# A change to a kernel

A Trainium2 kernel in raw Bass. Each change is traced through the code before it is run; then its result is given, and at the end why.

## The inputs

The reference program's inputs, by name, type and shape:

~~~text
L0_attn_x: float32 [1, 2048, 128]
L0_attn_w_down_q: float32 [64, 128]
L0_attn_w_down_kv: float32 [64, 128]
L0_attn_w_up_q: float32 [1024, 64]
L0_attn_w_up_k: float32 [1024, 64]
L0_attn_w_up_v: float32 [1024, 64]
L0_attn_w_out: float32 [128, 1024]
L0_attn_ln_scale: float32 [128]
L0_attn_ln_bias: float32 [128]
L0_ffn_Wg: float32 [16, 128]
L0_ffn_W1: float32 [16, 128, 128]
L0_ffn_b1: float32 [16, 128]
L0_ffn_W2: float32 [16, 128, 128]
L0_ffn_b2: float32 [16, 128]
L0_ffn_W3: float32 [16, 128, 128]
L0_ffn_b3: float32 [16, 128]
L1_attn_W_dkv: float32 [128, 32]
L1_attn_W_uk: float32 [32, 512]
L1_attn_W_uv: float32 [32, 512]
L1_attn_W_dq: float32 [128, 64]
L1_attn_W_uq: float32 [64, 512]
L1_attn_W_qr: float32 [64, 256]
L1_attn_W_kr: float32 [128, 32]
L1_attn_W_out: float32 [512, 128]
L1_attn_idx_wq: float32 [128, 256]
L1_attn_idx_wk: float32 [128, 64]
L1_attn_idx_w: float32 [4]
L1_attn_raw_delta: float32 [16]
L1_ffn_t_emb: float32 [4, 128]
L1_ffn_sw1: float32 [128, 256]
L1_ffn_sb1: float32 [256]
L1_ffn_sw3: float32 [128, 256]
L1_ffn_sb3: float32 [256]
L1_ffn_sw2: float32 [256, 128]
L1_ffn_sb2: float32 [128]
L1_ffn_w1: float32 [8, 128, 128]
L1_ffn_b1: float32 [8, 128]
L1_ffn_w2: float32 [8, 128, 128]
L1_ffn_b2: float32 [8, 128]
~~~

## The kernel

This version passes the check below. Parts that the changes do not touch are left out, as marked.

~~~python
import math
from contextlib import ExitStack
import numpy as np
import concourse.bass as bass
from concourse import mybir
F32 = mybir.dt.float32
F16 = mybir.dt.float16
BF16 = mybir.dt.bfloat16
U16 = mybir.dt.uint16
U32 = mybir.dt.uint32
ALU = mybir.AluOpType
ACT = mybir.ActivationFunctionType
AX = mybir.AxisListType
P = 128
T = 2048
NT = T // P
D = 128
CH = 512
NCH = T // CH
# ... lines 20 to 28 left out
H1 = 8
DH1 = 64
CKV = 32
CQ = 64
ROPE1 = 32
HALF1 = ROPE1 // 2
NIDX = 4
KTS = 96
LW = 64
FAR = KTS - LW
# ... lines 39 to 44 left out
        self.eng, self.sem, self.n = eng, sem, 0
    def mark(self, ins):
        ins.then_inc(self.sem, 1)
        self.n += 1
    def wait(self):
        self.eng.wait_ge(self.sem, self.n)
    def link(self, ins):
        self.mark(ins)
        self.wait()
# ... lines 54 to 61 left out
def layer_norm(dve, own, src, dst, work, var_ready, std_ready, k, normed=None):
# ... lines 63 to 72 left out
        ins = dve.tensor_scalar(dst[:, i, :], src[:, i, :], mv[:, i, 0:1], rstd[:, i:i + 1], ALU.subtract, ALU.mult)
# ... lines 74 to 82 left out
def allocators(nc, ctx):
    return (lambda n, s, d: ctx.enter_context(nc.sbuf_tensor(n, s, d)),
            lambda n, s, d: ctx.enter_context(nc.psum_tensor(n, s, d)),
            lambda n: ctx.enter_context(nc.semaphore(n)))
# ... lines 87 to 91 left out
        sb, ps, sem = allocators(nc, ctx)
        xh = sb("xh", [P, NT, D], F32)
        hT = sb("hT", [P, T], F32)
        scale = sb("ln_scale", [P, 1], F32)
# ... lines 96 to 106 left out
        var0, std0, own_sem = sem("var0"), sem("std0"), sem("dve_own0")
        scaled, xh_ready, hT_bank, hT_ready, lat_bank, hi_ready, lat_ready, ones, first_low = (
            sem(n) for n in ("scaled", "xh_ready", "hT_bank", "hT_ready", "lat_bank_full", "lat_hi_ready", "lat_ready",
                             "ones", "first_low"))
# ... lines 111 to 117 left out
            def _(sp):
                rows = dram["x"].rearrange("(t p) d -> p t d", p=P)
                for c in range(NCH):
                    sp.dma_start(x[:, 4 * c:4 * c + 4, :], rows[:, 4 * c:4 * c + 4, :]).then_inc(x_in[c], 16)
                for dst, src in ((ident, "ident"), (scale, "ln_scale"), (bias, "ln_bias"), (wdq, "wdq"),
                                 (wdkv, "wdkv")):
                    sp.dma_start(dst[:], dram[src]).then_inc(small_in, 16)
                for i, w in enumerate(WEIGHTS):
                    cols = slice(0, first_heads(w))
                    sp.dma_start(keep["stage"][i][:, cols], dram[w][:, cols]).then_inc(first_in, 16)
                sp.dma_start(keep["cos"][:], dram["cos0"]).then_inc(keep["rope_in"], 16)
                sp.dma_start(keep["sin"][:], dram["sin0"]).then_inc(keep["rope_in"], 16)
                for i, w in enumerate(WEIGHTS):
                    cols = slice(first_heads(w), keep[w].shape[1])
                    sp.dma_start(keep["stage"][i][:, cols], dram[w][:, cols]).then_inc(keep["w_in"], 16)
                sp.dma_start(keep["w_out"][:], dram["w_out"]).then_inc(keep["head_w_in"], 16)
                sp.dma_start(keep["ident16"][:], dram["ident16"]).then_inc(keep["head_w_in"], 16)
            @block.scalar
            def _(act):
                for k in range(2):
                    act.wait_ge(var0, k + 1)
                    act.activation(std[:], var[:], ACT.Sqrt).then_inc(std0, 1)
                act.wait_ge(scaled, 1)
                for i in range(NT):
                    ins = act.activation(xh[:, i, :], x[:, i, :], ACT.Identity, bias=shift[:, i:i + 1],
                                         scale=inner[:, i:i + 1])
                    if i % 4 == 3:
                        ins.then_inc(xh_ready, 1)
                act.wait_ge(first_in, len(WEIGHTS) * 16)
                for i, w in enumerate(WEIGHTS):
                    cols = slice(0, first_heads(w))
                    act.activation(keep[w][:, cols], keep["stage"][i][:, cols], ACT.Copy).then_inc(first_high, 1)
                for n in range(len(products)):
                    act.wait_ge(lat_bank, n + 1)
                    act.activation(halves(n)[0], bank[n % 4][:], ACT.Copy).then_inc(hi_ready, 1)
# ... lines 153 to 187 left out
            def _(pool):
                for m in range(2):
                    pool.memset(keep["v"][m][:, :, DH0:DH0 + 1], 1.0).then_inc(ones, 1)
                pool.wait_ge(ones, 2)
                for m in range(2):
                    pool.memset(keep["k_b"][m][LAT0:LAT0 + 1, :], 1.0).then_inc(ones, 1)
                pool.wait_ge(ones, 4)
                pool.wait_ge(scaled, 1)
                for i, w in enumerate(WEIGHTS):
                    cols = slice(0, first_heads(w))
                    pool.wait_ge(first_high, i + 1)
                    pool.tensor_tensor(keep[w][0:LAT0, cols], keep["stage"][i][0:LAT0, cols], keep[w][0:LAT0, cols],
                                       ALU.subtract).then_inc(first_low, 1)
                pool.wait_ge(first_low, len(WEIGHTS))
            @block.tensor
            def _(pe):
                pe.wait_ge(small_in, 5 * 16)
                def turn(c):
                    if c >= 2:
                        pe.wait_ge(hT_ready, c - 1)
                    pe.wait_ge(xh_ready, c + 1)
                    for j in range(4):
                        ins = pe.transpose(turned[c % 2][:, j * P:(j + 1) * P], xh[:, 4 * c + j, :], ident[:])
                    ins.then_inc(hT_bank, 1)
                for c in range(NCH):
                    turn(c)
                for n, (kind, c) in enumerate(products):
                    if n >= 4:
                        pe.wait_ge(lat_ready, n - 3)
                    pe.wait_ge(hT_ready, c + 1)
                    pe.matmul(bank[n % 4][:], (wdkv if kind == "kv" else wdq)[:], hT[:, c * CH:(c + 1) * CH], start=True,
                              stop=True).then_inc(lat_bank, 1)
# ... lines 220 to 226 left out
SLOTS = 5
WIDE = 3
# ... lines 229 to 259 left out
        sb, ps, sem = allocators(nc, ctx)
# ... lines 261 to 387 left out
                            dve.tensor_tensor(term[r % 2][:], bank, keep["cos"][:, cols], ALU.mult
                                              ).then_inc(aux_free, 1)
                        else:
                            dve.tensor_tensor(bank, bank, keep["sin"][:, cols], ALU.mult).then_inc(rope_turned, 1)
# ... lines 392 to 548 left out
        sb, _, sem = allocators(nc, ctx)
        keep = {"ident": ident, "ident16": sb("ident16", [P, P], F16)}
# ... lines 551 to 585 left out
DOWN_LAG = 3
def layer0_experts(nc, dram, x, ident):
    with ExitStack() as ctx:
        sb, ps, sem = allocators(nc, ctx)
# ... lines 590 to 602 left out
        total = sb("gate_total", [P, NT], F32)
# ... lines 604 to 614 left out
        work = norm_work(sb, "1")
# ... lines 616 to 638 left out
        with nc.Block() as block:
            @block.sync
            def _(sp):
                for dst, src in ((wg, "wg"), (b2, "e0_b2"), (iota, "iota")):
                    sp.dma_start(dst[:], dram[src]).then_inc(small_in, 16)
                def load(e, m):
                    for j, n in enumerate(("e0_w1", "e0_w3", "e0_w2")):
                        sp.dma_start(w[m][:, j, :], dram[n][bass.ds(e, 1), :, :].rearrange("a d i -> (a d) i")
                                     ).then_inc(w_in[m], 16)
                    sp.dma_start(b13[m][:], dram["e0_b13"][bass.ds(e, 1), :, :].rearrange("a i j -> (a i) j")
                                 ).then_inc(w_in[m], 16)
                def expert(e, m, ahead):
                    if not known(e, RING0):
                        sp.wait_ge(down_full, (e - RING0 + 1) * NCH)
                    load(e, m)
                every_expert(sp, expert)
# ... lines 655 to 735 left out
                def mark(mask, n, count):
                    places = iota[:, 0:n].unsqueeze(1).broadcast_to([P, NT, n])
                    for k in range(count):
                        own.link(dve.tensor_tensor(hit[:, :, 0:n] if k else mask, places,
                                                   atf[:, :, k:k + 1].broadcast_to([P, NT, n]), ALU.is_equal))
                        if k:
                            own.link(dve.tensor_tensor(mask, mask, hit[:, :, 0:n], ALU.add))
# ... lines 743 to 793 left out
            def _(pe):
# ... lines 795 to 833 left out
                def expert(e, m, ahead):
                    pe.wait_ge(w_lo_ready, e + 1)
                    for c in range(NCH):
# ... lines 837 to 847 left out
                        if not known(n, DOWN_LAG):
                            before = (c - DOWN_LAG) % NCH
# ... lines 850 to 854 left out
KW = CKV + ROPE1
QW = 2 * ROPE1 + CKV
NQ = H1 * ROPE1
GROUP = 16
NG = P // GROUP
HALF = NG // 2
WIN = 2 * P
# ... lines 862 to 867 stand in the diff
    own.mark(eng.tensor_tensor(turned, mu, cos, ALU.mult))
    lo, hi = slice(0, HALF1), slice(HALF1, ROPE1)
    last = lambda ap, cols: ap[(slice(None),) * (ap.ndim - 1) + (cols,)]
    own.mark(eng.tensor_tensor(last(swapped, lo), last(mu, hi), last(sin, lo), ALU.mult))
    own.mark(eng.tensor_tensor(last(swapped, hi), last(mu, lo), last(sin, hi), ALU.mult))
    own.wait()
    return eng.tensor_tensor(dst, turned, swapped, ALU.add)
def projections1(nc, dram, x, ident, keep):
    with ExitStack() as ctx:
        sb, ps, sem = allocators(nc, ctx)
# ... lines 878 to 883 left out
        wo = sb("a1_wo", [DH1, H1, D], F32)
        wqq = sb("wqq", [CQ, H1 * CKV + NQ], F32)
# ... lines 886 to 901 stand in the diff
             "u_ready", "ln_ready", "near_ready", "hi_ready", "low_free", "mu_ready"))
        rows, QN, near, nout, qi, ki_hi, ki_lo = (
            keep[n] for n in ("rows", "queries", "near_keys", "nout", "qi", "ki_hi", "ki_lo"))
        loads = [(wkvr, "wkvr"), (wdq, "a1_wdq"), (wuq, "wuq"), (wuk, "wuk"), (wqq[:, H1 * CKV:], "wqr"),
                 (wuv, "wuv"), (wo, "a1_wo"), (widxq, "widxq"), (widxk, "widxk"), (keep["idx_w"], "idx_w"),
# ... lines 907 to 924 stand in the diff
            def _(sp):
                for dst, src in loads:
                    sp.dma_start(dst if isinstance(dst, bass.AP) else dst[:], dram[src]).then_inc(w_in, 16)
# ... lines 928 to 937 stand in the diff
                    copies = {
# ... lines 939 to 953 left out
                    kv = src[:].rearrange("p (t k) -> p t k", k=KW)
                    act.wait_ge(full, n + 1)
                    for out, in_ in copies[kind]():
                        ins = act.activation(out, in_, ACT.Copy, scale=SCALE1 if kind == "wqq" else 1.0)
                    ins.then_inc(hi_ready if kind in ("ki", "qi") else free, 1)
                for n, job in enumerate(jobs):
                    if job[0] in ("ki", "qi") or job in free_no:
                        drain(n)
                    for k in begin.get(job, []):
# ... lines 963 to 974 stand in the diff
                layer_norm(dve, own, x, xn, work, var, std, 0, normed)
                dve.memset(near[:, 0:P], 0.0).then_inc(near_ready, 1)
                def new_keys():
                    dve.wait_ge(mu_ready, 1)
# ... lines 979 to 986 stand in the diff
                        cols = slice(i * CH, (i + 1) * CH)
                        dve.wait_ge(hi_ready, hi_no[kind, i])
                        dve.tensor_tensor(ki_lo[:, cols], src[0:DH1, :], ki_hi[0:DH1, cols], ALU.subtract
                                          ).then_inc(low_free, 1)
                    elif kind == "qi":
                        low = qi[DH1:, i // NCH, (i % NCH) * CH:(i % NCH + 1) * CH]
                        dve.wait_ge(hi_ready, hi_no[kind, i])
                        dve.tensor_tensor(low, src[DH1:, :], low, ALU.subtract).then_inc(low_free, 1)
                    elif kind == "q" and i % 2:
                        dve.wait_ge(full, n + 1)
                        dve.tensor_copy(QN[:, i, :, ROPE1:ROPE1 + CKV],
                                        src[:, 0:H1 * CKV].rearrange("p (h c) -> p h c", h=H1))
                        dve.tensor_copy(QN[:, i, :, 0:ROPE1], src[:, H1 * CKV:].rearrange("p (h r) -> p h r", h=H1)
# ... lines 1000 to 1015 stand in the diff
                    kind, i = jobs[n]
                    b = bank[n % 4]
                    before = jobs[n - 4] if n >= 4 else None
                    if before in free_no:
                        pe.wait_ge(free, free_no[before])
                    if before in low_no:
                        pe.wait_ge(low_free, low_no[before])
# ... lines 1023 to 1043 left out
                    elif kind == "nout":
                        for h in range(4):
                            ins = mm(b[0:CKV, h * D:(h + 1) * D], wuv[:, 4 * i + h, :], wo[:, 4 * i + h, :])
                    else:
# ... lines 1048 to 1053 stand in the diff
                    if n == NCH:
                        pe.wait_ge(w_in, len(loads) * 16)
                        pe.wait_ge(free, NCH)
                    if (kind, i) == ("q", 0):
                        pe.wait_ge(free, free_no["wqq", 0])
# ... lines 1059 to 1097 stand in the diff
    j = slot - A_SLOT
    group = lambda kind, j: [(kind, j // NG, j % NG)] if 0 <= j < NT * NG else []
    before = [w[1:] for w in ranking.get(slot - 1, []) if w[0] == "idx"]
# ... lines 1101 to 1103 left out
    work = [("relu", *w) for w in before]
# ... lines 1105 to 1109 left out
    work += [("q", t + 1, Q_SLOTS.index(j % NG))] if j % NG in Q_SLOTS and 0 <= t < NT - 1 else []
    work += group("den", j - 4) + group("norm", j - 5)
# ... lines 1112 to 1121 stand in the diff
    with ExitStack() as ctx:
        sb, ps, sem = allocators(nc, ctx)
        rows, QN, near, nout, qi, ki_hi, ki_lo, mask = (
            keep[n] for n in ("rows", "queries", "near_keys", "nout", "qi", "ki_hi", "ki_lo", "mask"))
        index = [sb(f"index{i}", [P, T], F32) for i in range(2)]
# ... lines 1127 to 1137 stand in the diff
        probsT = sb("a1_probsT", [P, 3, NG, P], F32)
        biggest = sb("biggest", [P, NG], F32)
        den = sb("a1_den", [P, NG], F32)
        ctxT = sb("ctxT", [CKV, H1, P], F32)
        score = [ps(f"a1_score{i}", [P, CH], F32) for i in range(3)]
# ... lines 1143 to 1155 stand in the diff
        TURNS = ("q", "far", "p", "y")
        order = [w for w in schedule if w[0] in TURNS]
# ... lines 1158 to 1182 stand in the diff
                        pool.indirect_dma_start(far[m][:, i, :], None, keep["table"],
                                                bass.IndirectOffsetOnAxis(ap=placeT[t % PLACES][:, i:i + 1], axis=0)
                                                ).then_inc(far_in[m][i // 16], 16)
            @block.scalar
            def _(act):
                def empty_turn(kind, t, i):
                    n = turn_no[kind, t, i]
                    src = turn[n % 2]
                    act.wait_ge(turn_full, n)
                    if kind == "q":
                        if t >= 2:
                            act.wait_ge(score_full, (t - 1) * NG)
                        half = slice(4 * (i % 2), 4 * (i % 2) + 4)
# ... lines 1196 to 1246 left out
            def _(dve):
                own = Order(dve, own_sem)
                def rank(t, i):
# ... lines 1250 to 1252 left out
                    if i == 0:
                        dve.wait_ge(summed, sums_done(idx_no["idx", t, len(index_chunks(t)) * NIDX - 1]))
                        cols, cap = (slice(0, w), keep["cap0"]) if t == 0 else (slice(w - P, w), keep["cap"])
                        own.mark(dve.tensor_tensor(values[:, cols], values[:, cols], cap[:], ALU.min))
                    elif i % 3 == 1:
                        own.wait()
                        own.mark(dve.max(top[:], values))
                    elif i % 3 == 2:
                        own.wait()
                        own.mark(dve.max_index(place[:, r:r + 8], top[:], values))
                    elif r + 8 < FAR:
                        own.wait()
                        own.mark(dve.match_replace(values, top[:], values, -3.4e38))
                    else:
# ... lines 1267 to 1275 stand in the diff
                    elif kind == "sum":
# ... lines 1277 to 1279 left out
                        values = index[t % 2][:, lo:hi]
                        if h == 0:
                            continue
                        dve.wait_ge(relu_ready, n)
                        if h == 1:
                            dve.wait_ge(first_ready, (n - 1) // NIDX + 1)
                        else:
                            dve.wait_ge(summed, sums_done(n - 1))
                        dve.scalar_tensor_tensor(values, relu[h - 1][:, 0:hi - lo], keep["idx_w"][:, h:h + 1], values,
# ... lines 1289 to 1313 stand in the diff
                        n = t * NG + i
                        dve.wait_ge(score_full, n + 1)
                        if t >= 1:
                            dve.wait_ge(exp_ready, n - NG + 1)
                        dve.tensor_reduce(biggest[:, i:i + 1], score[n % 3][:, 0:SC], AX.X, ALU.max, negate=True
                                          ).then_inc(shift_ready, 1)
                    elif kind == "y":
                        n = turn_no[kind, t, i]
                        dve.wait_ge(turn_full, n)
                        dve.tensor_tensor(x[:, t, :], x[:, t, :], turn[n % 2][:, 0:P], ALU.add).then_inc(y_added, 1)
# ... lines 1324 to 1327 left out
            def _(pe):
                def fill_turn(kind, t, i):
                    n = turn_no[kind, t, i]
                    b = turn[n % 2]
                    before = order[n - 3] if n > 2 else None
                    if before and before[0] == "y":
                        pe.wait_ge(y_added, before[1] + 1)
                    elif before:
                        pe.wait_ge(turn_free, free_no[before])
# ... lines 1337 to 1343 stand in the diff
                        pe.wait_ge(ctx_copied, 2 * t + 2)
                    for j in range(4):
                        out = b[:, j * P:(j + 1) * P]
                        if kind == "q":
# ... lines 1348 to 1354 stand in the diff
                            ins = pe.transpose(out, probs[:, g, (i // 2) * P:(i // 2 + 1) * P], ident[:])
# ... lines 1356 to 1359 left out
                    ins.then_inc(turn_full, 1)
                def scores(t, g):
                    n = t * NG + g
                    b = score[n % 3]
                    pe.wait_ge(turn_free, max(free_no["q", t, 3], free_no["far", t, g // 2]))
# ... lines 1365 to 1374 left out
                    for j in range(4):
                        i = 4 * g + j
                        half = slice(KW * (i % 2), KW * (i % 2) + KW)
                        queries, keys = qT[t % 2][half, 1, i], farT[half, g // 2 % 2, i % 8 // 2, :]
                        ins = pe.matmul(b[32 * j:32 * j + 32, WIN:SC], queries.rearrange("k a h -> k (a h)"), keys,
                                        start=False, stop=(j == 3), skip_group_check=True)
                    ins.then_inc(score_full, 1)
                def sums(t, c):
                    pe.wait_ge(turn_free, free_no["p", t, 4 + c])
# ... lines 1384 to 1387 left out
                    for part in parts:
                        pe.matmul(out, rows[:, t - 1 + part, 0:CKV],
                                  probsT[:, part, HALF * c:HALF * c + HALF, :].rearrange("p g l -> p (g l)"),
# ... lines 1391 to 1397 stand in the diff
                for kind, t, i in schedule:
# ... lines 1399 to 1415 left out
def layer1_attention(nc, dram, x, ident):
    with ExitStack() as ctx:
        sb, _, sem = allocators(nc, ctx)
        keep = {
            "rows": sb("rows", [P, NT, KW], F32),
            "queries": sb("queries", [P, NT, H1, QW], F32),
            "near_keys": sb("near_keys", [KW, P + T], F32),
            "nout": sb("nout", [CKV, H1, D], F32),
            "qi": sb("qi", [P, NIDX, T], F16),
            "ki_hi": sb("ki_hi", [P, T], F16),
            "ki_lo": sb("ki_lo", [DH1, T], F16),
            "idx_w": sb("idx_w", [P, NIDX], F32),
            "cap0": sb("cap0", [P, KTS], F32),
            "cap": sb("cap", [P, P], F32),
            "mask": sb("mask", [P, NG, SC], U16),
# ... lines 1431 to 1436 stand in the diff
        }
# ... lines 1438 to 1442 left out
CLASS = T // E1
KS = HS // P
CLASS_EXPERTS = [[(r * PRIME + k * HASH_OFF) % E1 for k in range(TOPK1)] for r in range(E1)]
def layer1_experts(nc, dram, x, ident):
    with ExitStack() as ctx:
        sb, ps, sem = allocators(nc, ctx)
# ... lines 1449 to 1463 left out
        part = [sb(f"e1_part{i}", [P, CLASS], F32) for i in range(2)]
        work = norm_work(sb, "3")
# ... lines 1466 to 1481 left out
            def _(sp):
                for dst, src in loads:
                    sp.dma_start(dst[:], dram[src]).then_inc(w_in, 16)
                rows = dram["out"].rearrange("(t p) d -> p t d", p=P)
                for c in range(NCH):
                    sp.wait_ge(out_ready, c + 1)
                    sp.dma_start(rows[:, 4 * c:4 * c + 4, :], x[:, 4 * c:4 * c + 4, :]).then_inc(out_done, 16)
                sp.wait_ge(out_done, NCH * 16)
# ... lines 1490 to 1587 left out
        sb, _, _ = allocators(nc, ctx)
# ... lines 1589 to 1594 left out
def tables():
# ... lines 1596 to 1599 left out
    angle = np.outer(np.arange(T, dtype=f32), inv)
    cos = np.concatenate([np.cos(angle), np.cos(angle)], -1)[:, ::2].T.astype(f32)
    sin = np.concatenate([np.sin(angle), np.sin(angle)], -1)[:, ::2].T.astype(f32)
# ... lines 1603 to 1606 left out
    def turn(steps, scale=1.0):
# ... lines 1608 to 1610 left out
    for name, steps, scale in (("k", place, 1.0), ("near", near, SCALE1), ("q", place, SCALE1)):
        for part, table in zip(("cos_", "sin_"), turn(steps, scale)):
# ... lines 1613 to 1618 left out
    row = np.arange(P)
    i4, quarter = row // 32, row % 32 // H1
# ... lines 1621 to 1629 stand in the diff
    return t
def layouts(a):
# ... lines 1632 to 1663 left out
        "idx_w": np.tile(a["L1_attn_idx_w"], (P, 1)),
# ... lines 1665 to 1676 left out
def kernel(**inputs):
# ... lines 1678 to 1680 left out
    arrays, dram = {}, {}
# ... lines 1682 to 1686 left out
        dram[name] = nc.dram_tensor("in_" + name, a.shape, mybir.dt.from_np(a.dtype), kind="ExternalInput").ap()
    dram["out"] = nc.dram_tensor("out_0", (T, D), F32, kind="ExternalOutput").ap()
    dram["key_table"] = nc.dram_tensor("key_table", (T, KW), F32, kind="Internal").ap()
# ... lines 1690 to 1692 left out
~~~

## The check

Each version is built for the chip and then run in the instruction-level simulator with its race detector on. The run must end, and the outputs must be finite and agree with the reference within bounds. A version can fail by a data race, a semaphore race, a deadlock, NaN or inf, wrong values, a read of memory that it has not written, or a refusal by the build. The simulator fills memory that was never written with NaN and refuses most reads of bytes that still belong to an earlier tile.

## Change 1, to the kernel above

~~~diff
--- before.py
+++ after.py
@@ -862,6 +862,10 @@
 SC = WIN + P
 SPIN = 2
 SOFT = 4
+RING = 3
+EARLY = 3
+GATHERED = 2
+TOP_OPS = 3 * (FAR // 8)
 def index_width(t):
     return KTS if t == 0 else t * P + P - LW
 def rotate(eng, own, dst, mu, cos, sin, turned, swapped):
@@ -886,16 +890,27 @@
         widxq = sb("widxq", [P, NIDX * P], F32)
         widxk = sb("widxk", [P, P], F32)
         mu_k = sb("mu_k", [P, NT, ROPE1], F32)
-        e = sb("softplus_e", [P, NT, H1 + 1, ROPE1], F32)
-        u = sb("softplus_u", [P, NT, H1 + 1, ROPE1], F32)
+        e = sb("softplus_e", [P, NT, H1, ROPE1], F32)
+        u = sb("softplus_u", [P, NT, H1, ROPE1], F32)
+        key_e = sb("softplus_key_e", [P, NT, ROPE1], F32)
+        key_u = sb("softplus_key_u", [P, NT, ROPE1], F32)
         cos_k = sb("cos_k", [P, NT, ROPE1], F32)
         sin_k = sb("sin_k", [P, NT, ROPE1], F32)
         xn = u[:].rearrange("p t h r -> p t (h r)")[:, :, 0:D]
-        spare = sb("a1_spare", [P, T], F32)
-        cqT = spare[0:CQ, :]
-        near_key = spare[:, 0:NT * KW].rearrange("p (t k) -> p t k", k=KW)
+        cqT = sb("cqT", [CQ, T], F32)
+        near_key = sb("near_key", [P, NT, KW], F32)
+        last_e, last_u = (part[:, NT - SOFT:].rearrange("p t h r -> p (t h r)") for part in (e, u))
+        first_index = [last_e[:, P * t * (t + 1) // 2:P * t * (t + 1) // 2 + index_width(t)] for t in range(EARLY)]
+        first_relu = [last_u[:, CH * h // 2 + P * h // 4:CH * h // 2 + P * h // 4 + index_width(EARLY - 1)] for h in range(NIDX - 1)]
+        first_top = sb("first_top", [P, 8], F32)
+        first_place = sb("first_place", [P, FAR], U32)
+        flipped = sb("first_flipped", [P, FAR], U32)
         work = norm_work(sb, "2")
         bank = [ps(f"a1_bank{i}", [P, CH], F32) for i in range(4)]
+        first_bank = [ps(f"first_bank{i}", [P, CH], F32) for i in range(2)]
+        first_full, first_relued, first_scaled, first_summed, flip = (sem("first_" + n) for n in (
+            "full", "relued", "scaled", "summed", "flip"))
+        far, placeT, place_ready, far_in = (keep[n] for n in ("far", "placeT", "place_ready", "far_in"))
         (w_in, turned, added, var, std, own_sem, normed, full, free, act_own, abs_ready, e_ready, u_ready, ln_ready,
          near_ready, hi_ready, low_free, mu_ready) = (sem("a1_" + n) for n in (
              "w_in", "turned", "added", "var", "std", "own", "normed", "full", "free", "act_own", "abs_ready", "e_ready",
@@ -907,18 +922,22 @@
                  (keep["cap0"], "cap0"), (keep["cap"], "cap"), (keep["mask"], "mask_first"), (keep["unit"], "unit"), (keep["cos_far"], "cos_far"),
                  (keep["sin_far"], "sin_far"), (cos_k, "cos_k"), (sin_k, "sin_k")]
         jobs = [("xnT", c) for c in range(NCH)] + [("kv", i) for i in range(2)]
+        later = [i for i in range(NIDX * NCH) if i % NCH]
+        jobs += [("ki", 0)] + [("qi", NCH * h) for h in range(NIDX)] + [("ki", c) for c in range(1, NCH)]
         jobs += [("cq", c) for c in range(NCH)] + [("wqq", 0)] + [("q", t) for t in range(NT)]
-        jobs += [("ki", c) for c in range(NCH)] + [("qi", i) for i in range(NIDX * NCH)]
+        jobs += [("qi", i) for i in later]
         jobs += [("nout", i) for i in range(2)] + [("near", c) for c in range(NCH)]
         by_vector = lambda kind, i: kind in ("ki", "qi") or (kind == "q" and i % 2 == 1)
         free_no = {j: n + 1 for n, j in enumerate(j for j in jobs if not by_vector(*j))}
         hi_no = {j: n + 1 for n, j in enumerate(j for j in jobs if j[0] in ("ki", "qi"))}
         low_no = {j: n + 1 for n, j in enumerate(j for j in jobs if by_vector(*j))}
         PARTS = 1 + NT // SOFT
-        begin = {("kv", 1): [0], ("ki", 1): [PARTS - 1],
+        begin = {("kv", 1): [0], ("qi", later[1]): [PARTS - 1],
                  **{("q", SOFT * k + 1): [k] for k in range(1, PARTS - 1)}}
-        finish = {("ki", 3): [0], **{("qi", 3 * k): [k] for k in range(1, PARTS)}}
-        soft = lambda buffer, k: buffer[:, :, H1, :] if k == 0 else buffer[:, SOFT * (k - 1):SOFT * k, 0:H1, :]
+        finish = {("qi", 0): [0], **{("qi", later[2 * k + 1]): [k] for k in range(1, PARTS)}}
+        scored = {("ki", 1): [(0, h) for h in range(NIDX)], ("ki", 2): [(1, 0), (1, 1)], ("ki", 3): [(1, 2), (1, 3)],
+                  ("cq", 0): [(2, 0), (2, 1)], ("cq", 1): [(2, 2), (2, 3)]}
+        soft = lambda buffer, k: {"e": key_e, "u": key_u}[buffer][:] if k == 0 else {"e": e, "u": u}[buffer][:, SOFT * (k - 1):SOFT * k]
         pre = lambda k: mu_k[:] if k == 0 else QN[:, SOFT * (k - 1):SOFT * k, :, 0:ROPE1]
         with nc.Block() as block:
             @block.sync
@@ -928,10 +947,30 @@
                 sp.wait_ge(keep["rows_ready"], 1)
                 sp.dma_start(keep["table"].rearrange("(t p) d -> p t d", p=P), rows[:]).then_inc(keep["table_out"], 16)
                 sp.wait_ge(keep["table_out"], 16)
+            @block.gpsimd
+            def _(pool):
+                pool.wait_ge(keep["table_out"], 16)
+                for t in range(GATHERED):
+                    pool.wait_ge(place_ready, t + 1)
+                    for i in range(gathers(t)):
+                        pool.indirect_dma_start(far[t][:, i, :], None, keep["table"],
+                                                bass.IndirectOffsetOnAxis(ap=placeT[t][:, i:i + 1], axis=0)
+                                                ).then_inc(far_in[t][i // 16], 16)
             @block.scalar
             def _(act):
                 act.wait_ge(var, 1)
                 act.activation(work[3][:], work[2][:], ACT.Sqrt).then_inc(std, 1)
+                def first_positive(t, h):
+                    n, w = NIDX * t + h + 1, index_width(t)
+                    act.wait_ge(first_full, n)
+                    if h and t:
+                        act.wait_ge(first_summed, (NIDX - 1) * (t - 1) + h)
+                    act.activation((first_relu[h - 1] if h else first_index[t])[:, 0:w], first_bank[n % 2][:, 0:w],
+                                   ACT.Relu).then_inc(first_relued, 1)
+                    if h == 0:
+                        act.wait_ge(first_relued, n)
+                        act.activation(first_index[t], first_index[t], ACT.Copy, scale=keep["idx_w"][:, 0:1]
+                                       ).then_inc(first_scaled, 1)
                 def drain(n):
                     kind, i = jobs[n]
                     src = bank[n % 4]
@@ -963,12 +1002,14 @@
                         act.wait_ge(free, free_no[("q", SOFT * k - 2) if k else ("kv", 1)])
                         if k:
                             act.wait_ge(low_free, low_no["q", SOFT * k - 1])
-                        act.activation(soft(e, k), pre(k), ACT.Abs).then_inc(abs_ready, 1)
+                        act.activation(soft("e", k), pre(k), ACT.Abs).then_inc(abs_ready, 1)
                         act.wait_ge(abs_ready, k + 1)
-                        act.activation(soft(e, k), soft(e, k), ACT.Exp, scale=-1.0).then_inc(e_ready, 1)
+                        act.activation(soft("e", k), soft("e", k), ACT.Exp, scale=-1.0).then_inc(e_ready, 1)
                     for k in finish.get(job, []):
                         act.wait_ge(u_ready, k + 1)
-                        act.activation(soft(u, k), soft(u, k), ACT.Ln).then_inc(ln_ready, 1)
+                        act.activation(soft("u", k), soft("u", k), ACT.Ln).then_inc(ln_ready, 1)
+                    for t, h in scored.get(job, []):
+                        first_positive(t, h)
             @block.vector
             def _(dve):
                 own = Order(dve, own_sem)
@@ -979,8 +1020,41 @@
                     dve.tensor_copy(rows[:, :, CKV:], mu_k[:]).then_inc(keep["rows_ready"], 1)
                     dve.wait_ge(w_in, len(loads) * 16)
                     own.mark(dve.tensor_copy(near_key[:, :, ROPE1:], rows[:, :, 0:CKV]))
-                    rotate(dve, own, near_key[:, :, 0:ROPE1], mu_k[:], cos_k[:], sin_k[:], soft(e, 0), soft(u, 0)
+                    rotate(dve, own, near_key[:, :, 0:ROPE1], mu_k[:], cos_k[:], sin_k[:], soft("e", 0), soft("u", 0)
                            ).then_inc(near_ready, 1)
+                def first_sum(t, h):
+                    n, w = NIDX * t + h + 1, index_width(t)
+                    dve.wait_ge(first_relued, n)
+                    if h == 1:
+                        dve.wait_ge(first_scaled, t + 1)
+                    else:
+                        dve.wait_ge(first_summed, (NIDX - 1) * t + h - 1)
+                    dve.scalar_tensor_tensor(first_index[t], first_relu[h - 1][:, 0:w], keep["idx_w"][:, h:h + 1],
+                                             first_index[t], ALU.mult, ALU.add).then_inc(first_summed, 1)
+                def first_rank(t):
+                    values = first_index[t]
+                    dve.wait_ge(first_summed, (NIDX - 1) * (t + 1))
+                    last, cap = (values, keep["cap0"]) if t == 0 else (values[:, index_width(t) - P:], keep["cap"])
+                    own.link(dve.tensor_tensor(last, last, cap[:], ALU.min))
+                    for r in range(0, FAR, 8):
+                        own.link(dve.max(first_top[:], values))
+                        own.link(dve.max_index(first_place[:, r:r + 8], first_top[:], values))
+                        if r + 8 < FAR:
+                            own.link(dve.match_replace(values, first_top[:], values, -3.4e38))
+                    if t:
+                        dve.transpose(placeT[t][:], first_place[:]).then_inc(place_ready, 1)
+                        return
+                    dve.transpose(flipped[:], first_place[:]).then_inc(flip, 1)
+                    dve.wait_ge(flip, 1)
+                    for b in range(4):
+                        part = slice(P // 2 + 32 * (b // 2), P // 2 + 32 * (b // 2) + 32)
+                        ins = dve.tensor_copy(placeT[0][32 * b:32 * b + 32, 0:16],
+                                              flipped[part, 16 * (b % 2):16 * (b % 2) + 16])
+                        if b < 3:
+                            own.mark(ins)
+                        else:
+                            own.wait()
+                            ins.then_inc(place_ready, 1)
                 for n, (kind, i) in enumerate(jobs):
                     src = bank[n % 4]
                     if kind == "ki":
@@ -1000,16 +1074,21 @@
                                         ).then_inc(low_free, 1)
                     for k in begin.get((kind, i), []):
                         dve.wait_ge(e_ready, k + 1)
-                        own.link(dve.tensor_scalar(soft(u, k), soft(e, k), 1.0, None, ALU.add))
-                        dve.scalar_tensor_tensor(soft(e, k), soft(u, k), -1.0, soft(e, k), ALU.add, ALU.subtract
+                        own.link(dve.tensor_scalar(soft("u", k), soft("e", k), 1.0, None, ALU.add))
+                        dve.scalar_tensor_tensor(soft("e", k), soft("u", k), -1.0, soft("e", k), ALU.add, ALU.subtract
                                                  ).then_inc(u_ready, 1)
                     for k in finish.get((kind, i), []):
                         dve.wait_ge(ln_ready, k + 1)
-                        own.link(dve.tensor_tensor(soft(u, k), soft(u, k), soft(e, k), ALU.subtract))
-                        dve.scalar_tensor_tensor(pre(k), pre(k), 0.0, soft(u, k), ALU.max, ALU.add
+                        own.link(dve.tensor_tensor(soft("u", k), soft("u", k), soft("e", k), ALU.subtract))
+                        dve.scalar_tensor_tensor(pre(k), pre(k), 0.0, soft("u", k), ALU.max, ALU.add
                                                  ).then_inc(mu_ready, 1)
                         if k == 0:
                             new_keys()
+                    for t, h in scored.get((kind, i), []):
+                        if h:
+                            first_sum(t, h)
+                        if h == NIDX - 1:
+                            first_rank(t)
             @block.tensor
             def _(pe):
                 def fill(n):
@@ -1048,6 +1127,16 @@
                         for j in range(4):
                             ins = pe.transpose(b[0:KW, j * P:(j + 1) * P], near_key[:, 4 * i + j, :], ident[:])
                     ins.then_inc(full, 1)
+                def first_score(t, h):
+                    n, w = NIDX * t + h + 1, index_width(t)
+                    queries = slice(t * P, (t + 1) * P)
+                    if n == 1:
+                        pe.wait_ge(low_free, low_no["qi", NCH * (NIDX - 1)])
+                    if n > 2:
+                        pe.wait_ge(first_relued, n - 2)
+                    pe.matmul(first_bank[n % 2][:, 0:w], qi[:, h, queries], ki_hi[:, 0:w], start=True, stop=False)
+                    pe.matmul(first_bank[n % 2][:, 0:w], qi[0:DH1, h, queries], ki_lo[:, 0:w], start=False, stop=True
+                              ).then_inc(first_full, 1)
                 for n, (kind, i) in enumerate(jobs):
                     if n < NCH:
                         pe.wait_ge(normed, n + 1)
@@ -1059,39 +1148,33 @@
                     if (kind, i) == ("near", 0):
                         pe.wait_ge(near_ready, 2)
                     fill(n)
-RING = 3
+                    for t, h in scored.get((kind, i), []):
+                        first_score(t, h)
 NPAIR = NG // 2
 PLACES = 6
-A_SLOT = 24
-EARLY = 3
-EARLY_SLOTS = A_SLOT - 2
-RANK_SLOTS = NT * NG + NG
-RANK_OPS = 1 + 3 * (FAR // 8)
+A_SLOT = 3
+RANK_SLOTS = NG * (NT - 2) - 3
+RANK_OPS = 1 + TOP_OPS
 RANK_FIXED = 64
 Q_SLOTS = (0, 3, 4, 7)
 def index_schedule():
     slots = {}
     steps = []
-    for n in range(NT + 1):
+    for n in range(EARLY, NT + 1):
         idx = [("idx", n, i) for i in range(len(index_chunks(n)) * NIDX)] if n < NT else []
-        rank = [("rank", n - 1, i) for i in range(RANK_OPS)] if n else []
-        work = [w for i in range(len(idx) + len(rank)) for w in (idx[i:i + 1] + rank[i:i + 1])]
-        if n < EARLY:
-            for i, w in enumerate(work):
-                slots.setdefault((n * len(work) + i) * EARLY_SLOTS // (EARLY * len(work)), []).append(w)
-        else:
-            steps += work
+        rank = [("rank", n - 1, i) for i in range(RANK_OPS)] if n > EARLY else []
+        steps += [w for i in range(len(idx) + len(rank)) for w in (idx[i:i + 1] + rank[i:i + 1])]
     cost = lambda w: (index_width(w[1]) if w[0] == "rank" else 0 if w[2] % NIDX == 0 else
                       min(CH, index_width(w[1]) - w[2] // NIDX * CH)) + RANK_FIXED
-    total, done, shares = sum(map(cost, steps)), 0, RANK_SLOTS - EARLY_SLOTS
+    total, done = sum(map(cost, steps)), 0
     slot, scored = 0, {}
     for w in steps:
-        slot = max(slot, done * shares // total)
+        slot = max(slot, done * RANK_SLOTS // total)
         if w[0] == "idx":
             scored[w[1]] = slot
         else:
             slot = max(slot, scored.get(w[1], -1) + 1)
-        slots.setdefault(EARLY_SLOTS + slot, []).append(w)
+        slots.setdefault(slot, []).append(w)
         done += cost(w)
     return slots
 def selected_schedule(slot, ranking):
@@ -1112,10 +1195,17 @@
     work += sums.get((j + 1) % NG, []) if 0 <= c < NT else []
     work += [("sum", *w) for w in before]
     work += ranking.get(slot, [])
-    work += [("spin", k, 0) for k in range(NT // SPIN)] if j == -2 else []
+    k = (j + 3 + NG) // (NG * SPIN)
+    work += [("spin", k, 0)] if j == -2 or (j + 3 + NG) % (NG * SPIN) == 0 and 0 < k < NT // SPIN else []
     ahead = j + 2
-    work += [("keys", ahead // NG, ahead % NG // HALF)] if ahead % HALF == 0 and 0 <= ahead < NT * NG else []
+    work += [("keys", ahead // NG, ahead % NG // HALF)] if ahead % HALF == 0 and 0 <= ahead < NT * NG and ahead != HALF else []
     return work
+def gathers(t):
+    return 32 if t else 16
+def landed(t, half):
+    return 256 * (t // RING + (0 if t % RING == 0 and half else 1))
+def keys_no(t, half):
+    return 2 * t + half if t else 1
 def index_chunks(t):
     return [(lo, min(lo + CH, index_width(t))) for lo in range(0, index_width(t), CH)]
 def selected_attention(nc, dram, x, ident, keep):
@@ -1127,11 +1217,10 @@
         relu = [sb(f"relu{i}", [P, CH], F32) for i in range(1, NIDX)]
         top = sb("a1_top", [P, 8], F32)
         place = sb("place", [P, FAR], U32)
-        placeT = [sb(f"placeT{i}", [P, FAR], U32) for i in range(PLACES)]
-        far = [sb(f"far{i}", [P, 32, KW], F32) for i in range(RING)]
+        placeT, far, place_ready, far_in = (keep[n] for n in ("placeT", "far", "place_ready", "far_in"))
         turned = sb("far_turned", [P, 16, ROPE1], F32)
         swapped = sb("far_swapped", [P, 16, ROPE1], F32)
-        angle = far[RING - 1][:].rearrange("p i k -> p (i k)").rearrange("p (a t r) -> p a t r", a=4, t=NT)
+        angle = [sb(f"angle{i}", [P, 4, SPIN, ROPE1], F32) for i in range(2)]
         qT = [sb(f"qT{i}", [2 * KW, 2, 32, 4, H1], F32) for i in range(2)]
         farT = sb("farT", [2 * KW, 2, 4, P], F32)
         probs = sb("a1_probs", [P, NG, SC], F32)
@@ -1143,13 +1232,12 @@
         turn = [ps(f"a1_turn{i}", [P, CH], F32) for i in range(2)]
         idx = [ps(f"a1_idx{i}", [P, CH], F32) for i in range(2)]
         ctxp = ps("a1_ctx", [CKV, CH], F32)
-        (idx_full, relu_ready, summed, own_sem, place_ready, keys_ready, turn_full, turn_free, score_full, first_ready,
+        (idx_full, relu_ready, summed, own_sem, keys_ready, turn_full, turn_free, score_full, first_ready,
          shift_ready, exp_ready, den_ready, normed, ctx_full, ctx_copied) = (sem("a1_" + n) for n in (
-             "idx_full", "relu_ready", "summed", "own2", "place_ready", "keys_ready", "turn_full", "turn_free",
+             "idx_full", "relu_ready", "summed", "own2", "keys_ready", "turn_full", "turn_free",
              "score_full", "first_ready", "shift_ready", "exp_ready", "den_ready", "normed_p", "ctx_full", "ctx_copied"))
-        far_in = [[sem(f"far_in{i}{half}") for half in range(2)] for i in range(RING)]
-        mask_in, y_added, angles_in, queries_ready, q_copied = (sem(n) for n in (
-            "mask_in", "y_added", "angles_in", "queries_ready", "q_copied"))
+        mask_in, y_added, queries_ready, q_copied = (sem(n) for n in ("mask_in", "y_added", "queries_ready", "q_copied"))
+        angles_in = [sem(f"angles_in{i}") for i in range(2)]
         sums_done = lambda n: n - (n + NIDX - 1) // NIDX
         ranking = index_schedule()
         schedule = [w for slot in range(A_SLOT + (NT + 1) * NG) for w in selected_schedule(slot, ranking)]
@@ -1158,25 +1246,31 @@
         turn_no = {w: n + 1 for n, w in enumerate(order)}
         free_no = {w: n + 1 for n, w in enumerate(w for w in order if w[0] != "y")}
         idx_no = {w: n + 1 for n, w in enumerate(w for w in schedule if w[0] == "idx")}
+        rotations = [w for w in schedule if w[0] in ("keys", "spin")]
         with nc.Block() as block:
             @block.sync
             def _(sp):
-                for j, n in enumerate(("cos_q", "sin_q", "cos_near", "sin_near")):
-                    sp.dma_start(angle[:, j], dram[n]).then_inc(angles_in, 16)
+                def angles(k):
+                    if k >= 2:
+                        sp.wait_ge(queries_ready, 2 * (k - 1))
+                    for j, n in enumerate(("cos_q", "sin_q", "cos_near", "sin_near")):
+                        sp.dma_start(angle[k % 2][:, j], dram[n][:, SPIN * k:SPIN * k + SPIN, :]
+                                     ).then_inc(angles_in[k % 2], 16)
+                angles(0)
+                angles(1)
                 for t in range(NT):
                     if t == 2:
                         sp.wait_ge(score_full, NG)
                         sp.dma_start(mask[:], dram["mask"]).then_inc(mask_in, 16)
                     sp.wait_ge(turn_free, free_no["q", t, 1])
                     sp.dma_start(qT[t % 2][KW:2 * KW, 1], qT[t % 2][0:KW, 1]).then_inc(q_copied, 16)
+                    if t % SPIN and 2 + t // SPIN < NT // SPIN:
+                        angles(2 + t // SPIN)
             @block.gpsimd
             def _(pool):
-                pool.wait_ge(keep["table_out"], 16)
-                for t in range(NT):
+                for t in range(GATHERED, NT):
                     m = t % RING
                     pool.wait_ge(place_ready, t + 1)
-                    if t == RING - 1:
-                        pool.wait_ge(queries_ready, 2 * NT // SPIN)
                     if t >= RING:
                         pool.wait_ge(ctx_full, 2 * (t - RING + 1))
                     for i in range(32):
@@ -1267,9 +1361,17 @@
                         own.wait()
                         if t >= PLACES:
                             before = t - PLACES
-                            for half in far_in[before % RING]:
-                                dve.wait_ge(half, (before // RING + 1) * 256)
+                            for half in range(2):
+                                dve.wait_ge(far_in[before % RING][half], landed(before, half))
                         dve.transpose(placeT[t % PLACES][:], place[:]).then_inc(place_ready, 1)
+                def rotated_before(unit):
+                    n = rotations.index(unit)
+                    if n:
+                        kind, t, i = rotations[n - 1]
+                        if kind == "keys":
+                            dve.wait_ge(keys_ready, keys_no(t, i))
+                        else:
+                            dve.wait_ge(queries_ready, 2 * t + 2)
                 for kind, t, i in schedule:
                     if kind == "rank":
                         rank(t, i)
@@ -1289,25 +1391,23 @@
                                                  ALU.mult, ALU.add).then_inc(summed, 1)
                     elif kind == "keys":
                         m = t % RING
-                        dve.wait_ge(far_in[m][i], (t // RING + 1) * 256)
+                        dve.wait_ge(far_in[m][i], landed(t, i))
                         every = lambda ap: ap[:].unsqueeze(1).broadcast_to([P, 16, ROPE1])
                         part = far[m][:, 16 * i:16 * i + 16, CKV:]
-                        if t or i:
-                            dve.wait_ge(keys_ready, 2 * t + i)
-                        else:
-                            dve.wait_ge(queries_ready, 2 * NT // SPIN)
+                        rotated_before((kind, t, i))
                         rotate(dve, own, part, part, every(keep["cos_far"]), every(keep["sin_far"]), turned[:],
                                swapped[:]).then_inc(keys_ready, 1)
                     elif kind == "spin":
                         tiles = slice(SPIN * t, SPIN * t + SPIN)
-                        dve.wait_ge(angles_in, 4 * 16)
+                        dve.wait_ge(angles_in[t % 2], (t // 2 + 1) * 4 * 16)
+                        rotated_before((kind, t, i))
                         mu_q = QN[:, tiles, :, 0:ROPE1]
                         buffers = [ap[:].rearrange("p (t h) r -> p t h r", t=SPIN) for ap in (turned, swapped)]
                         for i, first in enumerate((ROPE1 + CKV, 0)):
-                            cos, sin = (angle[:, 2 * i + j, tiles].unsqueeze(2).broadcast_to([P, SPIN, H1, ROPE1])
+                            cos, sin = (angle[t % 2][:, 2 * i + j].unsqueeze(2).broadcast_to([P, SPIN, H1, ROPE1])
                                         for j in range(2))
-                            if t or i:
-                                dve.wait_ge(queries_ready, 2 * t + i)
+                            if i:
+                                dve.wait_ge(queries_ready, 2 * t + 1)
                             rotate(dve, own, QN[:, tiles, :, first:first + ROPE1], mu_q, cos, sin, *buffers
                                    ).then_inc(queries_ready, 1)
                     elif kind == "max":
@@ -1337,7 +1437,7 @@
                     if kind == "q" and i == 0:
                         pe.wait_ge(queries_ready, 2 * (t // SPIN) + 2)
                     if kind == "far" and i % 2 == 0:
-                        pe.wait_ge(keys_ready, 2 * t + i // 2 + 1)
+                        pe.wait_ge(keys_ready, keys_no(t, i // 2))
                     if kind == "p":
                         pe.wait_ge(normed, t * NG + HALF * (i % 2 + 1))
                     if kind == "y":
@@ -1348,7 +1448,8 @@
                             first = ROPE1 * (1 - i // 2)
                             ins = pe.transpose(out[0:KW, :], QN[:, t, 4 * (i % 2) + j, first:first + KW], ident[:])
                         elif kind == "far":
-                            rows_2 = far[t % RING][:, 8 * i + 2 * j:8 * i + 2 * j + 2, :]
+                            first = (8 * i + 2 * j) % gathers(t)
+                            rows_2 = far[t % RING][:, first:first + 2, :]
                             ins = pe.transpose(out, rows_2.rearrange("p i k -> p (i k)"), ident[:])
                         elif kind == "p":
                             g = HALF * (i % 2) + j
@@ -1391,7 +1492,7 @@
                                   start=(part == parts[0]), stop=False, skip_group_check=True)
                     for i in range(16 * c, 16 * c + 16):
                         cols = slice((i % 4) * 32, (i % 4 + 1) * 32)
-                        ins = pe.matmul(ctxp[:, (i % 16) * 32:(i % 16 + 1) * 32], far[t % RING][:, i, 0:CKV],
+                        ins = pe.matmul(ctxp[:, (i % 16) * 32:(i % 16 + 1) * 32], far[t % RING][:, i % gathers(t), 0:CKV],
                                         probsT[:, 2, i // 4, cols], start=False, stop=(i % 16 == 15),
                                         skip_group_check=True)
                     ins.then_inc(ctx_full, 1)
@@ -1431,6 +1532,10 @@
             "unit": sb("unit", [P, P], U16),
             "cos_far": sb("cos_far", [P, ROPE1], F32),
             "sin_far": sb("sin_far", [P, ROPE1], F32),
+            "far": [sb(f"far{i}", [P, 32, KW], F32) for i in range(RING)],
+            "placeT": [sb(f"placeT{i}", [P, FAR], U32) for i in range(PLACES)],
+            "far_in": [[sem(f"far_in{i}{half}") for half in range(2)] for i in range(RING)],
+            "place_ready": sem("a1_place_ready"),
             "rows_ready": sem("rows_ready"),
             "table_out": sem("table_out"),
             "table": dram["key_table"],
@@ -1621,9 +1726,10 @@
     l = (32 * quarter + i4)[:, None, None] + 4 * np.arange(NG)[None, :, None]
     s = np.arange(WIN)[None, None, :] - P
     gathered = np.broadcast_to(np.arange(P)[None, None, :] // FAR == quarter[:, None, None], (P, NG, P))
+    first_gathered = (l >= LW) & (np.arange(P)[None, None, :] // FAR == (l - LW) // 16)
     first = np.where(l < LW, (s >= 0) & (s < KTS), (s > l - LW) & (s <= l))
     rest = (s > l - LW) & (s <= l)
-    for name, keep in (("mask_first", [first, gathered & (l >= LW)]), ("mask", [rest, gathered])):
+    for name, keep in (("mask_first", [first, first_gathered]), ("mask", [rest, gathered])):
         t[name] = bfloat16(np.where(np.concatenate(keep, 2), 0.0, -1e30))
     t["unit"] = bfloat16(np.eye(P))
     t["iota"] = np.tile(np.arange(E0, dtype=f32), (P, 1))
~~~

### Trace

1. The diff in order.
- Constants: RING, EARLY, GATHERED and TOP_OPS move up.
- `projections1` allocations: `e`/`u` lose a head row; `key_e`, `key_u`, `cqT`, `near_key` get their own tensors; `first_index` aliases the last 4 tiles of `e`, `first_relu` those of `u`. Also new: `first_top`, `first_place`, `flipped`, two PSUM banks and five semaphores.
- Job order: `ki 0`, four `qi`, then `ki 1..3` come before `cq`. `begin`, `finish` and `soft` change; `scored` is added.
- Pool block: gathers for tiles 0 and 1 into `far[t]`.
- ACT `first_positive`, DVE `first_sum` and `first_rank`, PE `first_score`.
- Scheduling: A_SLOT 24 to 3; ranking starts at EARLY; `spin` spreads out; `keys` for tile 0 half 1 is dropped; `gathers`, `landed`, `keys_no` are added.
- `selected_attention`: double `angle` and `angles_in`, `rotated_before`, shared `far`/`placeT`, modulo indexing.
- `layer1_attention` keeps the moved buffers; `mask_first` changes.

2. Does `first_index` fit? `last_e` is 4*8*32 = 1024 floats per partition. Widths are 96, 192 and 320. Slices: t=0 0..96, t=1 128..320, t=2 384..704. They are disjoint and inside.

3. Does `first_relu` fit? Start is `CH * h // 2 + P * h // 4` and length is `index_width(EARLY - 1)` = 2*128+128-64 = 320. Starts: h=0 gives 0; h=1 gives 256+32 = 288; h=2 gives 512+64 = 576. The slices are 0..320, 288..608 and 576..896. All lie below 1024, but neighbours share 32 columns: 288..320 and 576..608. The pitch is 288 against a width of 320.

4. Do the shared columns get used? Uses are cut to `[:, 0:w]`. For t=0, w=96, and for t=1, w=192: 0..192, 288..480, 576..768, disjoint. For t=2, w=320, so the entire overlapping slices are touched. The question becomes whether waits order those accesses.

5. ACT writes for t=2. `act.wait_ge(first_summed, (NIDX - 1) * (t - 1) + h)` gives 4 for h=1, 5 for h=2, 6 for h=3. `first_summed` counts three per tile: t=0 takes it to 3, t=1 to 4, 5, 6, t=2 to 7, 8, 9. Each wait therefore guards only the previous tile's sum that read the same buffer, as though buffers were disjoint.

6. The pair (2,1) and (2,2). DVE's `first_sum(2, 1)` reads `first_relu[0][:, 0:320]`, columns 0..320 of `last_u`, after `first_relued` reaches 10; it increments `first_summed` to 7. ACT's (2,2) writes `first_relu[1][:, 0:320]`, columns 288..608, after `first_full` 11 and `first_summed` 5. Value 5 comes from (1,2), ahead of the (2,1) read. Could another wait hold ACT?

7. ACT at `cq 1` runs its drain, waiting `full`, then (2,2). PE for `cq 1` (job 15) waits on the bank of job 11, `ki 1`, whose `low_free` comes from DVE before (0,0). `first_score(2, 2)` has n=11 and waits `first_relued` 9. Neither chain includes sum (2,1). On DVE, that sum stands after `first_rank(1)`, a long linked run of `max`, `max_index` and `match_replace`, so ACT can easily get ahead. The write to 288..320 and the read are unordered.

8. The (2,3) write has the same gap: it writes 576..896 after sum 6, while sum (2,2), number 8, reads 288..608. Also the (2,1) write of 0..320 waits for 4 while sum (1,2), number 5, reads 288..480. ACT overwriting early would additionally give wrong scores for columns 288..319 of tile 2, but the missing order exists whatever the values.

9. Does `xn` in `u` clash? PE's `xnT` transposes precede all first scores, and MATMULs complete in program order according to the Trainium skill on TensorE; ACT waits `first_full`. That closes. Part 4 of `e`: the Abs follows `low_free` of `("q", 15)`, which DVE reaches after the ranking with `own.link` after its last use of `first_index`. Also closed.

10. Deadlock in the new chain? ACT (0,1) has no sum wait; (1,1) waits 1, which DVE supplies at job `ki 1` from relued 2 and scaled 1. PE waits `low_free` of `qi 12`, issued on DVE at job 10, before `ki 1`. The chain moves; at (2,2), value 5 arrives in DVE's `ki 3`.

11. PSUM: `first_bank` alternates n%2; PE waits `first_relued` n-2 before reuse. Banks `bank` plus `first_bank` are six of eight in the printed lines.

12. Tile 0 gathers: 16 transfers of 16 make 256 in `far_in[0][0]`; half 1 gets none. `landed(0, 0)` = 256, `landed(3, 0)` = 512, `landed(3, 1)` = 256. `keys_no`: tile 0 is 1, tile 1 is 2 and 3. With `keys` (0,1) dropped, counts agree. Columns 16..31 of `placeT[0]` stay unread, since `gathers(0)` is 16.

13. `angle` reuse: `sp.wait_ge(queries_ready, 2 * (k - 1))` for k=2 is 2, when spin 0 finished; DVE waits `(t // 2 + 1) * 64`. That closes. SBUF growth from the moved `far` (24 KiB) into the projection phase is sizeable, but the total cannot be formed, as allocations are left out.

14. Forecast: the overlap in `first_relu` at t=2 gives unordered ACT writes and DVE reads of `last_u` columns 288..320 and 576..608. The missing edge holds on every schedule, so the race detector should report a data race before the output comparison. A space refusal is the remaining uncertainty.

Verdict before the run: it fails with a data race (chance of passing: 4 in 100).

### Result

The version failed with a data race.

~~~text
RaceCondition: Single-core race (core 0)
WRITE(softplus_u) without proper synchronization with prior op READ(softplus_u) which is DVE instruction #2413, but this WRITE is only synchronized with DVE instructions through #2411.
Prior Instruction I-34077 : DVE TensorScalarPtr wait:S[first_summed]>=4 out=[dt.float32@softplus_e_set+3200:[[4096, 128], [1, 192]]] in=[dt.float32@softplus_u_set+3360:[[4096, 128], [1, 192]], dt.float32@idx_w_set+2:[[4, 128], [1, 1]], dt.float32@softplus_e_set+3200:[[4096, 128], [1, 192]]] op0=AluOpType.mult reverse0=False op1=AluOpType.add reverse1=False apply_transpose=False is_tensor_scalar_addr=False is_scalar_tensor_tensor=True is_tensor_tensor_scan=False negate_second_output=False  update:S[first_summed]++1
Current Instruction I-33830 : ACT Activation wait:S[first_summed]>=4 out=[dt.float32@softplus_u_set+3072:[[4096, 128], [1, 320]]] in=[dt.float32@first_bank0_set:[[512, 128], [1, 320]], 0, 1, 0] func=ActivationFunctionType.Relu  update:S[first_relued]++1
~~~

## Trying a fix

Step 8 of the trace found it: the prior read, at `softplus_u` +3360 with width 192, is sum (1,2); the write at +3072 with width 320 is relu (2,1), waiting only for `first_summed` 4. Buffers need a pitch of at least 320, which also closes step 6.

~~~diff
--- before.py
+++ after.py
@@ -902,5 +902,5 @@
         last_e, last_u = (part[:, NT - SOFT:].rearrange("p t h r -> p (t h r)") for part in (e, u))
         first_index = [last_e[:, P * t * (t + 1) // 2:P * t * (t + 1) // 2 + index_width(t)] for t in range(EARLY)]
-        first_relu = [last_u[:, CH * h // 2 + P * h // 4:CH * h // 2 + P * h // 4 + index_width(EARLY - 1)] for h in range(NIDX - 1)]
+        first_relu = [last_u[:, h * index_width(EARLY - 1):(h + 1) * index_width(EARLY - 1)] for h in range(NIDX - 1)]
         first_top = sb("first_top", [P, 8], F32)
         first_place = sb("first_place", [P, FAR], U32)
~~~

The three buffers become columns 0..320, 320..640 and 640..960 of the 1024 in `last_u`, so each wait for the previous sum on the same buffer is enough. No allocation or semaphore count changes, so space and progress stay as they were. The remaining risk is a second fault in the gathers, the spread spins or the new ranking slots, which the early race would have hidden; the printed counts there agree. Chance of passing: 88 in 100.

The patched version passed the check.

The run confirms that the 320-column pitch clears the reported pair, and that the projection-phase allocations build and the gathers, spread spins and new ranking slots pass the check; no hunk was tested alone. It does not show behaviour on a chip, where the patched version was not run. The patch cures the fault: the same waits now cover disjoint slices. It gives up no overlap of work and no part of the change.

## Why change 1 failed

The rule broken is that an overwrite must be ordered after every earlier reader of the same bytes, whichever slice name the reader used. It comes from the hardware model: the Trainium skill's architecture page calls unsynced concurrent access to the same memory a real hazard between engines.

Before the change nothing scored in `last_u`; the only such buffers were the separate `relu` tensors of `selected_attention`, which share no columns.

On a chip. A chip could read overwritten scores; whether the timing lands is not run. Likeliest is (2,2) overwriting before sum (2,1), which queues behind `first_rank(1)`.

The trace in hindsight. Steps 3 and 5 found the pitch and the waits, and step 8 names the message's pair.

Step 8's damage, "wrong scores for columns 288..319 of tile 2", does not fit that pair. There, `last_u` columns 288..319 hold (1,2), so tile 1's scores 0..31 would suffer. The sentence holds for the other two pairs it could mean: the (2,2) write before sum (2,1), and the (2,3) write before sum (2,2).

The steps leave out one more pair of an ACT write and a DVE read: the (2,2) write of 288..608 waits for 5, while sum (1,3), number 6, reads 576..768.

Step 1 says "RING, EARLY, GATHERED and TOP_OPS move up"; GATHERED and TOP_OPS are new names, while RING and EARLY move.

The four unordered pairs of an ACT write and a DVE read have the same cause and vanish in the patched version. Its build also settles the space doubt that step 13 left to unprinted allocations.

To carry over. When scratch slices are carved from one buffer with a computed pitch, compare the pitch with the widest slice used. Where slices overlap, each overwrite's wait must cover the readers of the neighbouring slices too.
